# A change to a kernel

A Trainium2 kernel in raw Bass. Each change is traced through the code before it is run; then its result is given, and at the end why.

## The inputs

From the reference program:

~~~python
kernel_name = 'mk_decoder_preln_d1_seqx_r2_945b1c'
~~~

The reference program's inputs, by name, type and shape:

~~~text
x: float32 [4, 1024, 512]
ctx_1024: float32 [4, 64, 512]
mask_Bx1xSxS2_ik1: int32 [4, 1, 1024, 64]
L0_attn_W_qkv: float32 [512, 1536]
L0_attn_W_out: float32 [512, 512]
L0_attn_b_out: float32 [512]
L0_xattn_Wq: float32 [512, 512]
L0_xattn_bq: float32 [512]
L0_xattn_Wk: float32 [512, 512]
L0_xattn_bk: float32 [512]
L0_xattn_Wv: float32 [512, 512]
L0_xattn_bv: float32 [512]
L0_xattn_Wo: float32 [512, 512]
L0_ffn_w1: float32 [512, 2048]
L0_ffn_b1: float32 [2048]
L0_ffn_w2: float32 [2048, 512]
L0_ffn_b2: float32 [512]
~~~

## The kernel

This version passes the check below. Parts that the changes do not touch are left out, as marked.

~~~python
import concourse.bass as bass
from concourse import mybir
from contextlib import ExitStack
P = 128
BATCH, SEQ, E = 4, 1024, 512
EC = E // P
TILE = 512
NB = TILE // P
TILES = BATCH * SEQ // TILE
TILES_PER_BATCH = SEQ // TILE
KEYS = 64
HEADS, HEAD_DIM = 16, 32
PAIRS = HEADS // 2
# ... lines 14 to 22 left out
VALUE_BANK = (1, 2, 3, 4)
SCORE_BANK = (0, 1, 2, 3, 5, 6, 7, 0)
# ... lines 25 to 31 stand in the diff
    fp32, fp32r, i32 = mybir.dt.float32, mybir.dt.float32r, mybir.dt.int32
    ALU, ACT, AX = mybir.AluOpType, mybir.ActivationFunctionType, mybir.AxisListType
    def product(pe, out_ap, lhs, rhs, start, stop):
        pe.matmul(out_ap, lhs[1], rhs[0], start=start, stop=False)
        pe.matmul(out_ap, lhs[0], rhs[1], start=False, stop=False)
        return pe.matmul(out_ap, lhs[0], rhs[0], start=False, stop=stop)
    def f(ap):
        return ap.bitcast(fp32)
    def cols(n, width=P):
        return slice(n * width, (n + 1) * width)
    x_blocks = x.rearrange("b (n p) e -> (b n) p e", p=P)
    out_blocks = out.rearrange("b (n p) e -> (b n) p e", p=P)
    x2_dram = nc.dram_tensor("x2_dram", (TILES * NB, P, E), fp32).ap()
# ... lines 45 to 47 left out
    with whole:
        def names(stack):
            def sb(name, shape, dt=fp32):
                return stack.enter_context(nc.sbuf_tensor(name, shape, dt))
            def pair(name, shape):
                return sb(name + "_hi", shape, fp32r), sb(name + "_lo", shape, fp32r)
            def sem(name):
                return stack.enter_context(nc.semaphore(name))
            return sb, pair, sem
        def at(hl, *index):
            return tuple(part[(slice(None),) + index] for part in hl)
        sb, pair, sem = names(whole)
        bank = [whole.enter_context(nc.psum_tensor(f"bank{i}", [P, TILE], fp32)) for i in range(8)]
        ident = sb("ident", [P, P])
        resid = sb("resid", [P, 2, NB, E])
# ... lines 63 to 67 left out
        mv1, mv2, mv3 = sb("mv1", [P, NB, 2]), sb("mv2", [P, NB, 2]), sb("mv3", [P, NB, 2])
        ve1, ve2, ve3 = sb("ve1", [P, NB]), sb("ve2", [P, NB]), sb("ve3", [P, NB])
        rstd1, rstd2, rstd3 = sb("rstd1", [P, NB]), sb("rstd2", [P, NB]), sb("rstd3", [P, NB])
        minus_half = sb("minus_half", [P, NB])
        x_loaded = [sem(f"x_loaded{i}") for i in range(NB)]
        x2_stored = [sem(f"x2_stored{i}") for i in range(NB)]
        x2_loaded = [sem(f"x2_loaded{i}") for i in range(NB)]
        w1_loaded = [sem(f"w1_loaded{i}") for i in range(STAGES)]
        w2_loaded = [sem(f"w2_loaded{i}") for i in range(STAGES)]
        ln1, ln2, ln3 = (tuple(sem(f"{n}_{what}") for what in ("stats", "mv", "ve", "rstd", "ready"))
                         for n in ("ln1", "ln2", "ln3"))
        z1_ready, z2_ready, z3_ready = ln1[4], ln2[4], ln3[4]
        z1T_done, z1T_hi, z1T_lo = sem("z1T_done"), sem("z1T_hi"), sem("z1T_lo")
        z2T_done, z2T_hi, z2T_lo = sem("z2T_done"), sem("z2T_hi"), sem("z2T_lo")
        z3T_done, z3T_hi, z3T_lo = sem("z3T_done"), sem("z3T_hi"), sem("z3T_lo")
        filled = sem("filled")
        def chunks(ap):
            return ap.rearrange("p (c t) -> p c t", c=EC)
        def norm_stats(dve, rows_of, mv, ln, t):
            for i in range(NB):
                dve.bn_stats(stats[:, i, :], rows_of(i)).then_inc(ln[0], 1)
            dve.wait_ge(ln[0], NB * (t + 1))
            dve.nop(nofuse=True)
            for i in range(NB):
                dve.bn_aggr(mv[:, i, :], stats[:, i, :]).then_inc(ln[1], 1)
        def norm_rstd(pool, mv, ve, rstd, ln, t):
            pool.wait_ge(ln[1], NB * (t + 1))
            pool.nop(nofuse=True)
            pool.tensor_scalar(ve[:, :], mv[:, :, 1], LN_EPS, None, ALU.add).then_inc(ln[2], 1)
            pool.wait_ge(ln[2], t + 1)
            pool.tensor_tensor(rstd[:, :], ve[:, :], minus_half[:, :], ALU.pow).then_inc(ln[3], 1)
        def norm_rows(dve, rows_of, mv, rstd, ln, t):
            dve.wait_ge(ln[3], t + 1)
            for i in range(NB):
                dve.tensor_scalar(zn[:, i, :], rows_of(i), mv[:, i, 0:1], rstd[:, i:i + 1],
                                  ALU.subtract, ALU.mult).then_inc(ln[4], 1)
        def transposed_rows(pe, ready, t, i, to_bank, done):
            pe.wait_ge(ready, NB * t + i + 1)
            for c in range(EC):
                last = pe.transpose(bank[to_bank][:, cols(c)], zn[:, i, cols(c)], ident[:, :])
            last.then_inc(done, 1)
        def transpose_high(act, i, from_bank, done, made, t):
            act.wait_ge(done, NB * t + i + 1)
            act.activation(zT[0][:, :, cols(i)], chunks(bank[from_bank][:, :]), ACT.Copy).then_inc(made, 1)
        def transpose_low(dve, i, from_bank, hi_made, made, t):
            dve.wait_ge(hi_made, NB * t + i + 1)
            dve.tensor_tensor(zT[1][:, :, cols(i)], chunks(bank[from_bank][:, :]), f(zT[0][:, :, cols(i)]),
                              ALU.subtract).then_inc(made, 1)
        def load_ff_weights(sp, c):
            s = c % STAGES
            sp.dma_start(w1_raw[:, s, :, :], w1[:, cols(c)].rearrange("(c p) n -> p c n", p=P)
                         ).then_inc(w1_loaded[s], 16)
            sp.dma_start(w2_raw[:, s, :], w2[cols(c), :]).then_inc(w2_loaded[s], 16)
        def load_x2(sp, t, slot, i):
            sp.dma_start(resid[:, slot, i, :], x2_dram[t * NB + i, :, :]).then_inc(x2_loaded[i], 16)
        layer = ExitStack()
        with layer:
            sb, pair, sem = names(layer)
# ... lines 126 to 128 left out
            wo = pair("wo", [P, EC, E])
            x_in = sb("x_in", [P, NB, E])
            bq_col = sb("bq_col", [P, EC])
            bout_row = sb("bout_row", [P, E])
# ... lines 133 to 138 stand in the diff
            with setup:
                sb, pair, sem = names(setup)
                RAWS, PARTS = 2 * NB, 8
# ... lines 142 to 145 left out
                values = sb("values", [P, BATCH, E])
                bk_col = sb("bk_col", [P, EC])
                bv_row = sb("bv_row", [P, E])
                raw_loaded = [sem(f"raw_loaded{i}") for i in range(RAWS)]
                ctx_loaded, bias_loaded = sem("ctx_loaded"), sem("bias_loaded")
                split_hi, split_lo, split_lo_pool = sem("split_hi"), sem("split_lo"), sem("split_lo_pool")
                ctx_hi, ctx_lo = sem("ctx_hi"), sem("ctx_lo")
                shaped, part_used = sem("shaped"), sem("part_used")
# ... lines 154 to 160 stand in the diff
                for c in range(EC):
                    CHUNKS += [wqkvT[2 * E + c * P:2 * E + (c + 1) * P, :], woutT[cols(c), :]]
                CHUNKS += [w[cols(c), :] for w in (xwkT, xwvT, xwqT, xwoT) for c in range(EC)]
                FOLDED = 24
                TARGET = [at(part, n % PARTS) for n in range(FOLDED)]
                TARGET += [at(w, c) for w in (wq, wo) for c in range(EC)]
                with nc.Block() as block:
                    @block.sync
                    def _(sp):
# ... lines 170 to 182 left out
                        sp.wait_ge(keys_out, EC)
                        sp.dma_start(keys_dram.rearrange("b p n -> p b n"),
                                     keysT[:, :, :, :].rearrange("p b c k -> p b (c k)")).then_inc(kv_stored, 16)
# ... lines 186 to 192 stand in the diff
                            act.wait_ge(raw_loaded[n % RAWS], 16 * (n // RAWS + 1))
                            if PARTS <= n < FOLDED:
                                act.wait_ge(part_used, (n - PARTS) // 2 + 1)
                            act.activation(TARGET[n][0], raw(n), ACT.Copy).then_inc(split_hi, 1)
                        def evacuate_high(hl, banks, done, made):
                            act.wait_ge(done, 1)
                            for m in range(EC):
                                act.activation(hl[0][:, m, :], bank[banks + m][:, :], ACT.Copy).then_inc(made, 1)
# ... lines 201 to 215 left out
                        act.wait_ge(keys_done, 1)
                        for m in range(EC):
# ... lines 218 to 223 stand in the diff
                            dve.wait_ge(split_hi, n + 1)
                            dve.tensor_tensor(TARGET[n][1], raw(n), f(TARGET[n][0]), ALU.subtract
                                              ).then_inc(split_lo, 1)
                        def evacuate_low(hl, banks, hi, made):
                            for m in range(EC):
                                dve.wait_ge(hi, m + 1)
                                dve.tensor_tensor(hl[1][:, m, :], bank[banks + m][:, :], f(hl[0][:, m, :]),
# ... lines 231 to 243 left out
                        for i in range(NB):
                            dve.wait_ge(x_loaded[i], 16)
                        norm_stats(dve, lambda i: x_in[:, i, :], mv1, ln1, 0)
                        norm_rows(dve, lambda i: x_in[:, i, :], mv1, rstd1, ln1, 0)
                        dve.wait_ge(bias_loaded, 64)
                        dve.wait_ge(values_done, 1)
# ... lines 250 to 255 stand in the diff
                        pool.memset(causal[:, :], 0.0).then_inc(filled, 1)
                        pool.memset(minus_half[:, :], -0.5).then_inc(filled, 1)
# ... lines 258 to 260 left out
                        pool.affine_select(out=ident[:, :], in_=ident[:, :], compare_op=ALU.not_equal, fill=1.0,
                                           base=0, pattern=[[-1, P]], channel_multiplier=1).then_inc(shaped, 1)
                        pool.affine_select(out=causal[:, :], in_=causal[:, :], compare_op=ALU.is_ge, fill=MASKED,
                                           base=0, pattern=[[-1, P]], channel_multiplier=1).then_inc(shaped, 1)
                        norm_rstd(pool, mv1, ve1, rstd1, ln1, 0)
# ... lines 266 to 269 left out
                        pool.wait_ge(shaped, 2)
                        pool.wait_ge(split_lo_pool, len(CHUNKS) - FOLDED)
                    @block.tensor
                    def _(pe):
                        def fold(first_chunk, banks, done):
                            for c in range(EC):
                                n = first_chunk + 2 * c
                                pe.wait_ge(split_lo, n + 2)
                                for m in range(EC):
                                    last = product(pe, bank[banks + m][:, :], at(part, n % PARTS, cols(m)),
                                                   at(part, (n + 1) % PARTS), c == 0, c == EC - 1)
                                last.then_inc(part_used if c < EC - 1 else done, 1)
                                if c == EC - 1:
                                    pe.wait_ge(done, 1)
# ... lines 284 to 288 left out
                        for c in range(EC):
                            pe.wait_ge(split_lo, 16 + c + 1)
                            for m in range(EC):
                                last = product(pe, bank[m][:, 0:BATCH * KEYS], at(part, (16 + c) % PARTS, cols(m)),
                                               at(ctx2, c, slice(None), 0), c == 0, c == EC - 1)
                        last.then_inc(keys_done, 1)
                        pe.wait_ge(wvo_lo, EC)
                        for c in range(EC):
                            pe.wait_ge(split_lo, 20 + c + 1)
                            for b in range(BATCH):
# ... lines 299 to 304 stand in the diff
                yv = pair("yv", [P, EC, TILE])
                qo = pair("qo", [P, EC, TILE])
# ... lines 307 to 312 left out
                prob = sb("prob", [P, NB, P])
# ... lines 314 to 316 left out
                mask_loaded, mask_ready = sem("mask_loaded"), sem("mask_ready")
                y_done, s1_done, v_done, pT_done, pv_done = (
                    sem("y_done"), sem("s1_done"), sem("v_done"), sem("pT_done"), sem("pv_done"))
                q_done, s2_done, o_done, proj_done = sem("q_done"), sem("s2_done"), sem("o_done"), sem("proj_done")
                y_hi, v_hi, pT_hi, q_hi, o_hi = sem("y_hi"), sem("v_hi"), sem("pT_hi"), sem("q_hi"), sem("o_hi")
                y_lo, v_lo, pT_lo, q_lo, o_lo = sem("y_lo"), sem("v_lo"), sem("pT_lo"), sem("q_lo"), sem("o_lo")
                s1_masked, s1_max, s1_bias, s1_exp, s1_den, s1_rden, prob_ready = (
                    sem("s1_masked"), sem("s1_max"), sem("s1_bias"), sem("s1_exp"), sem("s1_den"),
                    sem("s1_rden"), sem("prob_ready"))
                s2_masked, attn_full, attn_lo = sem("s2_masked"), sem("attn_full"), sem("attn_lo")
                kv_loaded, kv_hi, kv_ready = sem("kv_loaded"), sem("kv_hi"), sem("kv_ready")
                x_biased, x1_ready, x2_ready = sem("x_biased"), sem("x1_ready"), sem("x2_ready")
# ... lines 329 to 338 left out
                def pipeline(engine, step):
                    step(0, None, 0)
                    step(1, 0, 1)
                    with engine.Fori(0, (TILES - 2) // 2) as n:
                        for u in range(2):
                            step(2 * n + u + 2, 2 * n + u + 1, u)
                    step(None, TILES - 1, 0)
                def first(t):
                    return isinstance(t, int) and t == 0
                with nc.Block() as block:
                    @block.sync
                    def _(sp):
# ... lines 351 to 354 left out
                        def load_kv(t):
                            batch = t // TILES_PER_BATCH
# ... lines 357 to 362 stand in the diff
                            for i in range(NB):
                                sp.wait_ge(x1_ready, NB * t + i + 1)
                                load_x(sp, t + 1, i)
                            sp.wait_ge(kv_ready, len(BLOCKS) * (t + 1))
# ... lines 367 to 377 stand in the diff
                            pool.wait_ge(attn_full, PAIRS * b + j + 1)
                            pool.tensor_tensor(attn[1][:, j % 4, :], act_in[:, j % 3, :], f(attn[0][:, j % 4, :]),
                                               ALU.subtract).then_inc(attn_lo, 1)
# ... lines 381 to 386 stand in the diff
                            if a is not None:
                                pool.wait_ge(z1_ready, NB * (a + 1))
                                for i in range(NB):
                                    pool.tensor_tensor(x_in[:, i, :], x_in[:, i, :], bout_row[:, :], ALU.add
                                                       ).then_inc(x_biased, 1)
                            if b is not None:
                                for j in range(4, 8):
# ... lines 394 to 401 stand in the diff
                        def y_high(a, m):
                            act.wait_ge(y_done, EC * a + m + 1)
                            act.activation(yv[0][:, m, :], bank[4 + m][:, :], ACT.Copy).then_inc(y_hi, 1)
                        def v_high(a, i):
                            act.wait_ge(v_done, NB * a + i + 1)
                            act.activation(yv[0][:, i, :], bank[VALUE_BANK[i]][:, :], ACT.Copy).then_inc(v_hi, 1)
                        def o_high(b, m):
                            act.wait_ge(o_done, EC * b + m + 1)
                            act.activation(qo[0][:, m, :], bank[OUT_BANK[m]][:, :], ACT.Copy).then_inc(o_hi, 1)
                        def silu(b, j):
                            act.wait_ge(s2_masked, PAIRS * b + j + 1)
                            act.activation(attn[0][:, j % 4, :], act_in[:, j % 3, :], ACT.Silu)
                            act.activation(act_in[:, j % 3, :], act_in[:, j % 3, :], ACT.Silu
                                           ).then_inc(attn_full, 1)
                        def step(a, b, par):
                            if b is not None:
# ... lines 418 to 420 left out
                                for m in range(EC):
# ... lines 422 to 428 stand in the diff
                                for j in range(4):
                                    silu(b, j)
                            if a is not None:
# ... lines 432 to 434 left out
                                for i in range(NB):
                                    act.activation(prob[:, i, :], prob[:, i, :], ACT.Exp, bias=nbias[:, i:i + 1],
                                                   scale=SELF_SCALE, accum_out=sums[:, i:i + 1]
                                                   ).then_inc(s1_exp, 1)
# ... lines 439 to 470 stand in the diff
                    @block.vector
                    def _(dve):
                        def low(hl, m, from_bank, hi_made, made, value):
                            dve.wait_ge(hi_made, value)
                            dve.tensor_tensor(hl[1][:, m, :], bank[from_bank][:, :], f(hl[0][:, m, :]),
                                              ALU.subtract).then_inc(made, 1)
                        def v_low(a, i):
                            low(yv, i, VALUE_BANK[i], v_hi, v_lo, NB * a + i + 1)
                        def o_low(b, m):
                            low(qo, m, OUT_BANK[m], o_hi, o_lo, EC * b + m + 1)
                        def q_low(b, m):
                            dve.wait_ge(q_hi, EC * b + m + 1)
                            dve.scalar_tensor_tensor(qo[1][:, m, :], bank[m][:, :], bq_col[:, m:m + 1],
                                                     f(qo[0][:, m, :]), ALU.add, ALU.subtract).then_inc(q_lo, 1)
                        def mask_scores(b, j):
                            dve.wait_ge(s2_done, PAIRS * b + j + 1)
                            if j >= 3:
                                dve.wait_ge(attn_lo, PAIRS * b + j - 2)
                            dve.scalar_tensor_tensor(act_in[:, j % 3, :], bank[SCORE_BANK[j]][:, :], CROSS_SCALE,
                                                     mask_f[:, :], ALU.mult, ALU.mult).then_inc(s2_masked, 1)
                        def x1_rows(i, par):
                            return resid[:, par, i, :]
                        def step(a, b, par):
                            if a is not None and not first(a):
                                for i in range(NB):
# ... lines 496 to 501 stand in the diff
                                                  ).then_inc(mask_ready, 1)
# ... lines 503 to 506 left out
                                q_low(b, 1)
# ... lines 508 to 517 stand in the diff
                                dve.wait_ge(mask_ready, b + 1)
                                for j in range(4):
                                    mask_scores(b, j)
                            if a is not None:
# ... lines 522 to 524 left out
                                for i in range(NB):
                                    dve.tensor_tensor(prob[:, i, :], bank[0][:, cols(i)], causal[:, :], ALU.add
                                                      ).then_inc(s1_masked, 1)
                                dve.wait_ge(s1_masked, NB * (a + 1))
                                dve.reduce_max(nmax[:, :], prob[:, :, :], AX.X, negate=True).then_inc(s1_max, 1)
# ... lines 530 to 532 left out
                                v_low(a, 0)
                                v_low(a, 1)
# ... lines 535 to 539 left out
                                for i in range(NB):
                                    dve.tensor_scalar(prob[:, i, :], prob[:, i, :], rden[:, i:i + 1], None, ALU.mult
# ... lines 542 to 559 stand in the diff
                                    dve.wait_ge(pv_done, NB * a + i + 1)
                                    if b is not None and not first(b):
                                        dve.wait_ge(x2_stored[i], 16 * b)
                                    dve.tensor_tensor(x1_rows(i, par), bank[BLOCK_BANK[i]][:, :], x_in[:, i, :],
                                                      ALU.add).then_inc(x1_ready, 1)
                                dve.wait_ge(x1_ready, NB * (a + 1))
# ... lines 566 to 571 left out
                                dve.nop(nofuse=True)
                                for i in range(NB):
# ... lines 574 to 586 stand in the diff
                                                  resid[:, 1 - par, i, :], ALU.add).then_inc(x2_ready, 1)
                            if b is not None:
                                for i in range(3):
                                    second_residual(i)
                            if a is not None:
                                for i in range(NB):
                                    transpose_low(dve, i, BLOCK_BANK[i], z2T_hi, z2T_lo, a)
                            if b is not None:
                                second_residual(3)
# ... lines 596 to 605 stand in the diff
                            project(VALUE_BANK[i], lambda c: at(zT, c, cols(i)), lambda c: at(wvo, c), v_done)
                        def cross_scores(m):
                            rows = [cols(n, 2 * HEAD_DIM) for n in range(2)]
                            for hl_k, hl_q in ((1, 0), (0, 1), (0, 0)):
                                for n, r in enumerate(rows):
                                    last = pe.matmul(bank[SCORE_BANK[2 * m + n]][:, :], kb[hl_k][r, m, :],
                                                     qo[hl_q][r, m, :], start=(hl_k, hl_q) == (1, 0),
                                                     stop=(hl_k, hl_q) == (0, 0))
                                    if (hl_k, hl_q) == (0, 0):
                                        last.then_inc(s2_done, 1)
                        def cross_output(b, m):
                            pe.wait_ge(attn_lo, PAIRS * b + 2 * m + 2)
                            for n in range(2):
                                j = 2 * m + n
                                last = product(pe, bank[OUT_BANK[m]][:, :], at(vb, j), at(attn, j % 4),
# ... lines 621 to 628 stand in the diff
                                for m in range(EC):
# ... lines 630 to 636 stand in the diff
                                pe.wait_ge(kv_ready, len(BLOCKS) * (b + 1))
                                for m in range(2):
                                    pe.wait_ge(q_lo, EC * b + 2 * m + 2)
                                    cross_scores(m)
                            if a is not None:
# ... lines 642 to 661 stand in the diff
                                    pe.wait_ge(s1_masked, NB * (a + 1))
# ... lines 663 to 676 stand in the diff
                                    pe.wait_ge(s2_masked, PAIRS * (b + 1))
                                for i in range(NB):
                                    if i >= 2:
# ... lines 680 to 696 stand in the diff
                                for i in range(NB):
                                    transposed_rows(pe, z2_ready, a, i, BLOCK_BANK[i], z2T_done)
# ... lines 699 to 702 left out
        with feed:
            sb, pair, sem = names(feed)
# ... lines 705 to 710 left out
            out_stored = [sem(f"out_stored{i}") for i in range(NB)]
            b_loaded, x2_biased = sem("b_loaded"), sem("x2_biased")
            w1_hi, w1_lo, w2_hi, w2_lo = sem("w1_hi"), sem("w1_lo"), sem("w2_hi"), sem("w2_lo")
            up_done, hid_full, hid_lo, out_ready = sem("up_done"), sem("hid_full"), sem("hid_lo"), sem("out_ready")
            down_done, rows_done = sem("down_done"), sem("rows_done")
            DOWNS = FC - 1
            def feed_tiles(engine, step):
                step(0, True, 0)
                with engine.Fori(0, (TILES - 2) // 2) as n:
                    for u in range(2):
                        step(2 * n + u + 1, True, 1 - u)
                step(TILES - 1, False, 1)
            def splits_weights(t):
                return isinstance(t, int) and t == 0
            with nc.Block() as block:
                @block.sync
                def _(sp):
                    def step(t, more, par):
                        if splits_weights(t):
                            sp.dma_start(b1_col[:, :], b1).then_inc(b_loaded, 16)
# ... lines 731 to 741 stand in the diff
                                load_x2(sp, t + 1, 1 - par, i)
                        for i in range(NB):
                            sp.wait_ge(out_ready, NB * t + i + 1)
                            sp.dma_start(out_blocks[t * NB + i, :, :], resid[:, par, i, :]
                                         ).then_inc(out_stored[i], 16)
                    feed_tiles(sp, step)
                    for i in range(NB):
                        sp.wait_ge(out_stored[i], 16 * TILES)
                @block.gpsimd
# ... lines 751 to 756 stand in the diff
                    def split_w2(c):
                        s = c % STAGES
# ... lines 759 to 762 left out
                                           ).then_inc(w2_lo, 1)
                    def step(t, more, par):
# ... lines 765 to 775 stand in the diff
                    def split_w1(c):
                        act.wait_ge(w1_loaded[c % STAGES], 16 * (c // STAGES + 1))
                        act.activation(w1p[0][:, :, cols(c)], w1_raw[:, c % STAGES, :, :], ACT.Copy
                                       ).then_inc(w1_hi, 1)
                    def step(t, more, par):
                        for c in range(FC):
                            if splits_weights(t) and c + 2 < FC:
# ... lines 783 to 786 left out
                            act.activation(hid[0][:, c % 4, :], bank[4 + c % 3][:, :], ACT.Gelu,
# ... lines 788 to 790 left out
                            act.activation(gelu_out[:, c % 2, :], bank[4 + c % 3][:, :], ACT.Gelu,
# ... lines 792 to 800 left out
                def _(dve):
                    def split_w1(c):
                        dve.wait_ge(w1_hi, c + 1)
                        dve.tensor_tensor(w1p[1][:, :, cols(c)], w1_raw[:, c % STAGES, :, :],
                                          f(w1p[0][:, :, cols(c)]), ALU.subtract).then_inc(w1_lo, 1)
                    def step(t, more, par):
                        for c in range(FC):
                            if splits_weights(t) and c + 2 < FC:
                                split_w1(c + 2)
                            if c == 8 and more:
                                for i in range(NB):
                                    dve.wait_ge(x2_loaded[i], 16 * (t + 2))
                                dve.nop(nofuse=True)
                                norm_stats(dve, lambda i: resid[:, 1 - par, i, :], mv3, ln3, t + 1)
                            if c == 12 and more:
                                dve.wait_ge(z3T_done, NB * (t + 1))
# ... lines 817 to 823 left out
                        dve.wait_ge(x2_biased, NB * (t + 1))
# ... lines 825 to 832 left out
                def _(pe):
                    def up(t, c):
# ... lines 835 to 838 left out
                        for k in range(EC):
                            last = product(pe, bank[4 + c % 3][:, :], at(w1p, k, cols(c)), at(zT, k),
                                           k == 0, k == EC - 1)
                        last.then_inc(up_done, 1)
                    def down(t, c):
# ... lines 844 to 848 left out
                        for i in range(NB):
                            last = product(pe, bank[i][:, :], at(hid, c % 4, cols(i)), at(w2p, c),
                                           c == 0, c == FC - 1)
                            if c == FC - 1:
                                last.then_inc(rows_done, 1)
                        if c < FC - 1:
                            last.then_inc(down_done, 1)
                    def next_rows(t, i):
                        transposed_rows(pe, z3_ready, t + 1, i, LN3_BANK[i], z3T_done)
                    def step(t, more, par):
                        pe.wait_ge(z3T_lo, NB * (t + 1))
# ... lines 860 to 902 left out
~~~

## The check

Each version is built for the chip and then run in the instruction-level simulator with its race detector on. The run must end, and the outputs must be finite and agree with the reference within bounds. A version can fail by a data race, a semaphore race, a deadlock, NaN or inf, wrong values, a read of memory that it has not written, or a refusal by the build. The simulator fills memory that was never written with NaN and refuses most reads of bytes that still belong to an earlier tile.

## Change 1, to the kernel above

~~~diff
--- before.py
+++ after.py
@@ -25,7 +25,7 @@
 OUT_BANK = (3, 4, 5, 1)
 BLOCK_BANK = (6, 7, 0, 2)
 PROJ_BANK = (3, 4, 5, 1)
-FIRST_BANK = (2, 6, 7, 0)
+FIRST_BANK = (4, 5, 6, 7)
 LN3_BANK = (7, 5, 6, 4)
 def decoder_layer_program(nc, x, ctxT, mask, wqkvT, woutT, b_out, xwqT, bq, xwkT, bk, xwvT, bv, xwoT,
                           w1, b1, w2, b2, out):
@@ -133,6 +133,7 @@
             causal = sb("causal", [P, P])
             kb = pair("kb", [P, EC, P])
             vb = pair("vb", [P, PAIRS, P])
+            kv_stored = sem("kv_stored")
             def load_x(sp, t, i):
                 sp.dma_start(x_in[:, i, :], x_blocks[t * NB + i, :, :]).then_inc(x_loaded[i], 16)
             setup = ExitStack()
@@ -154,7 +155,7 @@
                 wqk_done, wvo_done, keys_done, values_done = (
                     sem("wqk_done"), sem("wvo_done"), sem("keys_done"), sem("values_done"))
                 wqk_hi, wqk_lo, wvo_hi, wvo_lo = sem("wqk_hi"), sem("wqk_lo"), sem("wvo_hi"), sem("wvo_lo")
-                keys_out, values_out, kv_stored = sem("keys_out"), sem("values_out"), sem("kv_stored")
+                keys_out, values_out = sem("keys_out"), sem("values_out")
                 def raw(n):
                     return resid[:, n % RAWS // NB, n % NB, :]
                 CHUNKS = [wqkvT[h * E + c * P:h * E + (c + 1) * P, :] for c in range(EC) for h in (0, 1)]
@@ -186,7 +187,6 @@
                         sp.wait_ge(values_out, BATCH)
                         sp.dma_start(values_dram.rearrange("b p n -> p b n"), values[:, :, :]
                                      ).then_inc(kv_stored, 16)
-                        sp.wait_ge(kv_stored, 32)
                     @block.scalar
                     def _(act):
                         def split_high(n):
@@ -218,6 +218,8 @@
                             act.activation(keysT[:, :, m, :], bank[m][:, 0:BATCH * KEYS].rearrange(
                                 "p (b k) -> p b k", b=BATCH), ACT.Identity, bias=bk_col[:, m:m + 1]
                                 ).then_inc(keys_out, 1)
+                        for i in range(NB):
+                            transpose_high(act, i, i, z1T_done, z1T_hi, 0)
                     @block.vector
                     def _(dve):
                         def split_low(n):
@@ -250,6 +252,8 @@
                         for b in range(BATCH):
                             dve.tensor_tensor(values[:, b, :], bank[4 + b][:, :], bv_row[:, :], ALU.add
                                               ).then_inc(values_out, 1)
+                        for i in range(NB):
+                            transpose_low(dve, i, i, z1T_hi, z1T_lo, 0)
                     @block.gpsimd
                     def _(pool):
                         pool.memset(ident[:, :], 0.0).then_inc(filled, 1)
@@ -299,6 +303,10 @@
                                 last = product(pe, bank[4 + b][:, :], at(ctx2, c, b), at(part, (20 + c) % PARTS),
                                                c == 0, c == EC - 1)
                         last.then_inc(values_done, 1)
+                        pe.wait_ge(shaped, 2)
+                        pe.wait_ge(keys_out, EC)
+                        for i in range(NB):
+                            transposed_rows(pe, z1_ready, 0, i, i, z1T_done)
             both = ExitStack()
             with both:
                 sb, pair, sem = names(both)
@@ -357,6 +365,7 @@
                             sp.dma_start(keys_now[:, :, :].rearrange("p c k -> p (c k)"), keys_dram[batch, :, :]
                                          ).then_inc(kv_loaded, 16)
                             sp.dma_start(values_now[:, :], values_dram[batch, :, :]).then_inc(kv_loaded, 16)
+                        sp.wait_ge(kv_stored, 32)
                         load_kv(0)
                         load_mask(0)
                         with sp.Fori(0, TILES - 1) as t:
@@ -367,11 +376,11 @@
                             load_kv(t + 1)
                             sp.wait_ge(mask_ready, t + 1)
                             load_mask(t + 1)
+                        for i in range(NB):
+                            sp.wait_ge(x1_ready, NB * (TILES - 1) + i + 1)
+                            sp.dma_start(x_in[:, i, :], x2_dram[i, :, :]).then_inc(x_loaded[i], 16)
                         for c in range(STAGES):
                             load_ff_weights(sp, c)
-                        for i in range(NB):
-                            sp.wait_ge(x2_stored[i], 16 * (TILES - 1))
-                            load_x2(sp, 0, 0, i)
                     @block.gpsimd
                     def _(pool):
                         def silu_low(b, j):
@@ -381,6 +390,8 @@
                         def step(a, b, par):
                             if a is not None and not first(a):
                                 norm_rstd(pool, mv1, ve1, rstd1, ln1, a)
+                            if a is None:
+                                norm_rstd(pool, mv3, ve3, rstd3, ln3, 0)
                             if b is not None:
                                 for j in range(4):
                                     silu_low(b, j)
@@ -394,8 +405,6 @@
                                     silu_low(b, j)
                             if a is not None:
                                 norm_rstd(pool, mv2, ve2, rstd2, ln2, a)
-                            else:
-                                norm_rstd(pool, mv3, ve3, rstd3, ln3, 0)
                         pipeline(pool, step)
                     @block.scalar
                     def _(act):
@@ -422,7 +431,7 @@
                                     act.wait_ge(q_done, EC * b + m + 1)
                                     act.activation(qo[0][:, m, :], bank[m][:, :], ACT.Identity,
                                                    bias=bq_col[:, m:m + 1]).then_inc(q_hi, 1)
-                            if a is not None:
+                            if a is not None and not first(a):
                                 for i in range(NB):
                                     transpose_high(act, i, 4 + i, z1T_done, z1T_hi, a)
                             if b is not None:
@@ -439,32 +448,31 @@
                                 v_high(a, 0)
                                 v_high(a, 1)
                             if b is not None:
+                                if a is None:
+                                    for i in range(NB):
+                                        transpose_high(act, i, FIRST_BANK[i], z3T_done, z3T_hi, 0)
                                 o_high(b, 0)
                                 o_high(b, 1)
-                                for j in range(4, 8):
-                                    silu(b, j)
-                            if a is not None:
-                                v_high(a, 2)
+                                silu(b, 4)
+                                silu(b, 5)
+                            if a is not None:
                                 act.wait_ge(pT_done, a + 1)
                                 act.activation(probT[0][:, :], bank[1][:, :], ACT.Copy).then_inc(pT_hi, 1)
+                            if b is not None:
+                                silu(b, 6)
+                                silu(b, 7)
+                            if a is not None:
+                                v_high(a, 2)
                                 v_high(a, 3)
-                            else:
-                                transpose_high(act, 0, FIRST_BANK[0], z3T_done, z3T_hi, 0)
                             if b is not None:
                                 o_high(b, 2)
-                                if a is None:
-                                    transpose_high(act, 1, FIRST_BANK[1], z3T_done, z3T_hi, 0)
                                 o_high(b, 3)
-                            for i in range(NB) if a is not None else (2, 3):
-                                if a is not None:
+                            if a is not None:
+                                for i in range(NB):
                                     transpose_high(act, i, BLOCK_BANK[i], z2T_done, z2T_hi, a)
-                                else:
-                                    transpose_high(act, i, FIRST_BANK[i], z3T_done, z3T_hi, 0)
                             if b is not None:
                                 for i in range(NB):
                                     act.wait_ge(x2_ready, NB * b + i + 1)
-                                    if a is None:
-                                        act.wait_ge(x2_loaded[i], 16)
                                     act.dma_start(x2_dram[b * NB + i, :, :], resid[:, 1 - par, i, :]
                                                   ).then_inc(x2_stored[i], 16)
                         pipeline(act, step)
@@ -496,6 +504,10 @@
                                     dve.wait_ge(x_loaded[i], 16 * (a + 1))
                                 dve.nop(nofuse=True)
                                 norm_stats(dve, lambda i: x_in[:, i, :], mv1, ln1, a)
+                            if a is None:
+                                for i in range(NB):
+                                    dve.wait_ge(x_loaded[i], 16 * (TILES + 1))
+                                norm_stats(dve, lambda i: x_in[:, i, :], mv3, ln3, 0)
                             if b is not None:
                                 dve.wait_ge(mask_loaded, 32 * (b + 1))
                                 dve.tensor_scalar(mask_f[:, :], mask_i[:, :], 0.0, None, ALU.not_equal
@@ -508,10 +520,13 @@
                             if a is not None and not first(a):
                                 dve.wait_ge(z2T_done, NB * a)
                                 norm_rows(dve, lambda i: x_in[:, i, :], mv1, rstd1, ln1, a)
+                            if a is None:
+                                dve.wait_ge(z2T_done, NB * TILES)
+                                norm_rows(dve, lambda i: x_in[:, i, :], mv3, rstd3, ln3, 0)
                             if b is not None:
                                 q_low(b, 2)
                                 q_low(b, 3)
-                            if a is not None:
+                            if a is not None and not first(a):
                                 for i in range(NB):
                                     transpose_low(dve, i, 4 + i, z1T_hi, z1T_lo, a)
                             if b is not None:
@@ -542,18 +557,20 @@
                                                       ).then_inc(prob_ready, 1)
                             else:
                                 for i in range(NB):
-                                    dve.wait_ge(x2_loaded[i], 16)
-                                norm_stats(dve, lambda i: resid[:, 0, i, :], mv3, ln3, 0)
+                                    transpose_low(dve, i, FIRST_BANK[i], z3T_hi, z3T_lo, 0)
                             if b is not None:
                                 o_low(b, 0)
                                 o_low(b, 1)
-                                for j in range(4, 8):
+                                for j in range(4, 7):
                                     mask_scores(b, j)
                             if a is not None:
-                                v_low(a, 2)
                                 dve.wait_ge(pT_hi, a + 1)
                                 dve.tensor_tensor(probT[1][:, :], bank[1][:, :], f(probT[0][:, :]), ALU.subtract
                                                   ).then_inc(pT_lo, 1)
+                            if b is not None:
+                                mask_scores(b, 7)
+                            if a is not None:
+                                v_low(a, 2)
                                 v_low(a, 3)
                                 dve.wait_ge(x_biased, NB * (a + 1))
                                 for i in range(NB):
@@ -574,13 +591,8 @@
                                     dve.bn_aggr(mv2[:, i, :], stats[:, i, :]).then_inc(ln2[1], 1)
                                 norm_rows(dve, lambda i: x1_rows(i, par), mv2, rstd2, ln2, a)
                             else:
-                                norm_rows(dve, lambda i: resid[:, 0, i, :], mv3, rstd3, ln3, 0)
-                                transpose_low(dve, 0, FIRST_BANK[0], z3T_hi, z3T_lo, 0)
                                 o_low(b, 2)
-                                transpose_low(dve, 1, FIRST_BANK[1], z3T_hi, z3T_lo, 0)
                                 o_low(b, 3)
-                                transpose_low(dve, 2, FIRST_BANK[2], z3T_hi, z3T_lo, 0)
-                                transpose_low(dve, 3, FIRST_BANK[3], z3T_hi, z3T_lo, 0)
                             def second_residual(i):
                                 dve.wait_ge(proj_done, NB * b + i + 1)
                                 dve.tensor_tensor(resid[:, 1 - par, i, :], bank[PROJ_BANK[i]][:, :],
@@ -596,10 +608,8 @@
                         pipeline(dve, step)
                     @block.tensor
                     def _(pe):
-                        def project(to_bank, lhs, rhs, done, before_last=None):
+                        def project(to_bank, lhs, rhs, done):
                             for c in range(EC):
-                                if c == EC - 1 and before_last is not None:
-                                    pe.wait_ge(*before_last)
                                 last = product(pe, bank[to_bank][:, :], lhs(c), rhs(c), c == 0, c == EC - 1)
                             last.then_inc(done, 1)
                         def value_rows(i):
@@ -621,8 +631,12 @@
                                                n == 0, n == 1)
                             last.then_inc(o_done, 1)
                         def output_rows(b, i):
-                            project(PROJ_BANK[i], lambda c: at(qo, c, cols(i)), lambda c: at(wo, c), proj_done,
-                                    (o_lo, EC * (b + 1)) if i == 0 else None)
+                            for c in range(EC):
+                                if i == 0 and c > 0:
+                                    pe.wait_ge(o_lo, EC * b + c + 1)
+                                last = product(pe, bank[PROJ_BANK[i]][:, :], at(qo, c, cols(i)), at(wo, c),
+                                               c == 0, c == EC - 1)
+                            last.then_inc(proj_done, 1)
                         def step(a, b, par):
                             if b is not None:
                                 pe.wait_ge(z2T_lo, NB * (b + 1))
@@ -630,7 +644,7 @@
                                     if m == 1 and not first(b):
                                         pe.wait_ge(x2_ready, NB * b)
                                     project(m, lambda c: at(wq, c, cols(m)), lambda c: at(zT, c), q_done)
-                            if a is not None:
+                            if a is not None and not first(a):
                                 for i in range(NB):
                                     transposed_rows(pe, z1_ready, a, i, 4 + i, z1T_done)
                             if b is not None:
@@ -642,20 +656,23 @@
                                 pe.wait_ge(z1T_lo, NB * (a + 1))
                                 for m in range(EC):
                                     project(4 + m, lambda c: at(wqk, c, cols(m)), lambda c: at(zT, c), y_done)
+                                if b is not None:
+                                    pe.wait_ge(s2_masked, PAIRS * b + 4)
+                                value_rows(0)
                                 pe.wait_ge(y_lo, EC * (a + 1))
-                                if b is not None:
-                                    pe.wait_ge(s2_masked, PAIRS * b + 1)
                                 for i in range(NB):
                                     for c in range(EC):
                                         last = product(pe, bank[0][:, cols(i)], at(yv, c, cols(i)),
                                                        at(zT, c, cols(i)), c == 0, c == EC - 1)
                                 last.then_inc(s1_done, 1)
-                                if b is not None:
-                                    pe.wait_ge(s2_masked, PAIRS * b + 3)
-                                value_rows(0)
                                 value_rows(1)
-                            if b is not None:
+                            else:
+                                for i in range(NB):
+                                    transposed_rows(pe, z3_ready, 0, i, FIRST_BANK[i], z3T_done)
                                 pe.wait_ge(s2_masked, PAIRS * b + 4)
+                            if b is not None:
+                                if a is None:
+                                    pe.wait_ge(z3T_lo, NB)
                                 cross_output(b, 0)
                                 cross_output(b, 1)
                                 if a is not None:
@@ -663,14 +680,14 @@
                                 cross_scores(2)
                                 cross_scores(3)
                             if a is not None:
+                                pe.wait_ge(prob_ready, NB * (a + 1))
+                                pe.wait_ge(v_lo, NB * a + 2)
+                                for i in range(NB):
+                                    last = pe.transpose(bank[1][:, cols(i)], prob[:, i, :], ident[:, :])
+                                last.then_inc(pT_done, 1)
                                 if b is not None:
                                     pe.wait_ge(o_lo, EC * b + 2)
                                 value_rows(2)
-                                pe.wait_ge(prob_ready, NB * (a + 1))
-                                pe.wait_ge(v_lo, NB * a + 2)
-                                for i in range(NB):
-                                    last = pe.transpose(bank[1][:, cols(i)], prob[:, i, :], ident[:, :])
-                                last.then_inc(pT_done, 1)
                                 value_rows(3)
                                 pe.wait_ge(pT_lo, a + 1)
                                 if b is not None:
@@ -680,17 +697,9 @@
                                         pe.wait_ge(v_lo, NB * a + i + 1)
                                     product(pe, bank[BLOCK_BANK[i]][:, :], at(probT, cols(i)), at(yv, i), True, True
                                             ).then_inc(pv_done, 1)
-                            else:
-                                transposed_rows(pe, z3_ready, 0, 0, FIRST_BANK[0], z3T_done)
                             if b is not None:
                                 cross_output(b, 2)
-                                if a is None:
-                                    transposed_rows(pe, z3_ready, 0, 1, FIRST_BANK[1], z3T_done)
                                 cross_output(b, 3)
-                                if a is None:
-                                    transposed_rows(pe, z3_ready, 0, 2, FIRST_BANK[2], z3T_done)
-                                    transposed_rows(pe, z3_ready, 0, 3, FIRST_BANK[3], z3T_done)
-                                pe.wait_ge(o_lo, EC * b + 3)
                                 for i in range(3):
                                     output_rows(b, i)
                             if a is not None:
@@ -731,11 +740,15 @@
                             sp.dma_start(b2_row[:, :], b2.partition_broadcast(P)).then_inc(b_loaded, 16)
                             for i in range(NB):
                                 sp.wait_ge(x2_stored[i], 16 * TILES)
-                                load_x2(sp, 1, 1, i)
+                                load_x2(sp, 0, 0, i)
                             for c in range(STAGES, FC):
                                 sp.wait_ge(w1_lo, c - STAGES + 1)
                                 sp.wait_ge(w2_lo, c - STAGES + 1)
                                 load_ff_weights(sp, c)
+                                if c == 6:
+                                    sp.wait_ge(x2_biased, NB)
+                                    for i in range(NB):
+                                        load_x2(sp, 1, 1, i)
                         elif more:
                             for i in range(NB):
                                 sp.wait_ge(out_stored[i], 16 * t)
@@ -751,6 +764,9 @@
                 def _(pool):
                     def add_bias(t, slot):
                         pool.wait_ge(z3_ready, NB * (t + 1))
+                        if splits_weights(t):
+                            for i in range(NB):
+                                pool.wait_ge(x2_loaded[i], 16)
                         for i in range(NB):
                             pool.tensor_tensor(resid[:, slot, i, :], resid[:, slot, i, :], b2_row[:, :], ALU.add
                                                ).then_inc(x2_biased, 1)
@@ -765,11 +781,12 @@
                         if splits_weights(t):
                             for c in range(FC):
                                 split_w2(c)
+                                if c == 3:
+                                    add_bias(0, 0)
                         if more:
                             norm_rstd(pool, mv3, ve3, rstd3, ln3, t + 1)
                             add_bias(t + 1, 1 - par)
                     pool.wait_ge(b_loaded, 32)
-                    add_bias(0, 0)
                     feed_tiles(pool, step)
                 @block.scalar
                 def _(act):
~~~

### Trace

1. Hunks in order.
- FIRST_BANK becomes (4,5,6,7).
- `kv_stored` moves to the layer scope. Its wait leaves the setup block and stands before `load_kv(0)`.
- Setup gains tile 0's z1 transposes into banks 0..3, with zT high and low parts.
- SP's tail loads `x2_dram[i]` into `x_in` on `x_loaded`. The old `load_x2(sp, 0, 0, i)` moves to the feed block, and tile 1's load moves to c == 6.
- Pool moves norm_rstd for ln3 to the start of the last step.
- ACT reorders silu, pT, v and o, and z3 transposes come early. DVE does likewise, taking ln3 from `x_in`.
- PE: `value_rows(0)` goes before the scores, the pT transposes go before `value_rows(2)`, z3 transposes come early, and o_lo waits become per c.
- Feed: `add_bias(0, 0)` goes after `split_w2(3)` with an x2_loaded wait.

2. Trips: TILES = 8. `pipeline` runs (0,None,0), (1,0,1), then a=2..7 with b=1..6, then (None,7,0).

3. Setup transposes. Are banks 0..3 free? The keys product fills them, ACT's keys_out reads them, and PE has `pe.wait_ge(keys_out, EC)`. `ident` is covered by `pe.wait_ge(shaped, 2)`, and zn by z1_ready 1..4. ACT waits z1T_done 1..4 and DVE waits z1T_hi 1..4. Order on PE: values_done is incremented before keys_out is waited, and ACT's keys_out needs keys_done from PE, which is incremented earlier still. No cycle. The counters reach 4, so a=1 needs z1T_done 5..8, which agrees with the skipped a=0. Step (0,None) then meets `z1T_lo` 4.

4. The removed SP wait. Two store DMAs read `keysT` and `values`, which belong to the setup stack, and these bytes return to the pool for yv, qo, attn, act_in, masks, prob. Which new write can precede kv_stored 32? Mask loads and kv loads come behind SP's wait. act_in and attn follow mask_ready, hence mask_loaded, hence SP's wait. yv and prob writes in step 0 do not follow SP. By printed shapes yv and qo fill the first 32 KiB. `part` has 8 slots in two parts, 32 KiB if each slot is one row chunk of E, and ctx2 adds about 16 KiB, so with a stack layout yv lies under `part`, not under `values`. For `prob` (2 KiB) the place depends on left-out lines 142-145 and 307-312. keysT and values span roughly 48 to 64 KiB, and prob comes after yv, qo, and probably attn, act_in and masks, near or past 62 KiB. This stays open; the deciding lines are left out.

5. `value_rows(0)` before the scores. Bank 1 held score 1. `pe.wait_ge(s2_masked, PAIRS * b + 4)` covers banks 0..3, and DVE does masks 0..3 before its y work, so there is no cycle. Does v_high(a,0) overwrite `yv[0][:, 0, :]` while the scores still read yv? v_done 1 no longer implies the scores. On ACT, v_high(a,0) stands after the Exp activations on `prob`, whose input comes from DVE after s1_done, though the exact wait is in left-out lines 432-434. DVE's v_low(a,0) stands after `dve.wait_ge(s1_masked, NB * (a + 1))`. Both are then ordered.

6. The middle of a step, a=2, b=1. PE: cross_output 0,1 (banks 3,4), scores 4..7 (banks 5,6,7,0), then prob_ready, v_lo 10, pT into bank 1. v_lo 10 means value 0 has left bank 1. value_rows(2) into bank 3 waits o_lo 6, which covers bank 4 as well. ACT: o_high 0,1, silu 4,5, pT high, silu 6,7, v_high 2,3. DVE: o_low 0,1, masks 4,5,6, pT low, mask 7, v_low 2,3. Mask 6 needs attn_lo 8+4, mask 7 needs 8+5, which pool gives after silu(4). silu(5) needs only s2_masked 14. pT_done needs nothing later than prob_ready and v_lo 10. No cycle. act_in slot 0 for j=6 was used by j=3, freed by attn_lo 12.

7. Block outputs: s2_masked PAIRS*(b+1) covers banks 6,7,0; bank 2 held value 1, covered by v_lo. cross_output 3 takes bank 1 after pT_lo. These close.

8. `output_rows(b, 0)`, c=0, has no o_lo wait. With a present, o_lo EC*b+2 was waited. With a None, only cross_output(b,2) at attn_lo 8b+6 stands before it. That needs silu(5), hence s2_masked 8b+6, and mask 5 follows o_low 0 and 1 in DVE's FIFO, while silu(4) follows o_high 0,1 on ACT. The passing `silu` also lets one increment cover an earlier same-engine instruction. c=1,2,3 wait o_lo 2,3,4 past EC*b. Bank 5 for i=2 comes after o_lo 4. Ordered.

9. The last step. SP waits x1_ready 28+i+1 and reads tile 0 of x2_dram. Was its store complete? DVE waited `x2_stored[i], 16 * b` = 96 before x1 of tile 7, which covers tiles 0..5, and the seventh store is not yet issued then. x_in row i has had its last read by that x1 add. x_loaded[i] total: 8 loads plus one, 144 = 16*(TILES+1). Right.

10. ln3 there: stats is free since ln2's rstd was waited. Pool's norm_rstd is first in its step, so rstd3 arrives. zn is guarded by z2T_done 32. Transposes use banks 4..7: bank 4,5 projections were read before `x2_ready` NB*b, bank 6,7 before z2T_lo. zT is rewritten after z3T_done, behind the q products in PE order. PE then waits z3T_lo 4 before bank 4 and scores 5,6,7. ACT does silu 0..3 and then transposes; DVE masks 0..3, then lows. No cycle.

11. Feed. Slot 0 reload waits x2_stored 128. Pool's add_bias waits x2_loaded 16, then SP at c == 6 waits x2_biased 4 and loads slot 1, whose last store was also within the 128. x2_loaded reaches 32 for DVE's c == 8. Pool needs only chunks up to 3, loaded already. STAGES is left out; the c == 6 branch needs STAGES ≤ 6, likely as the loads prefetch only a few chunks. b2_row is covered by b_loaded 32.

12. No certain fault appears. The riskiest access is a step 0 write, `prob` above all, over setup bytes that the kv store DMA still reads; the chief line limiting it is `sp.wait_ge(kv_stored, 32)`, which orders everything behind mask and kv loads but not prob. A data race is the rival outcome; the forecast leans to a pass.

Verdict before the run: it passes the check (chance of passing: 62 in 100).

### Result

The version failed with a data race.

~~~text
RaceCondition: Single-core race (core 0)
WRITE(prob) without proper synchronization with prior op READ(values) that updates kv_stored to 32, but this WRITE only waited on kv_stored >= 0. The prior op is SDMA packets on HWDGE queue of SP (qSPDynamicHW) engines 0,1,2,3,4,5,6,7,8,9,10,11,12,13,14,15 (#42 on engine 0).
Prior Instruction I-120 :  SP DMACopy wait:S[values_out]>=4 out=[dt.float32@values_dram_set:[[512, 128], [65536, 4], [1, 512]]] in=[dt.float32@values_set:[[2048, 128], [512, 4], [1, 512]]] queue=qSPDynamicHW mode=Copy oob_is_err=True cce_op=AluOpType.bypass single_packet=False ant_dge_precooked=True  update:S[kv_stored]+=16
Current Instruction I-1421 : DVE TensorTensor wait:S[s1_done]>=1 out=[dt.float32@prob_set:[[512, 128], [1, 128]]] in=[dt.float32@bank0_set:[[512, 128], [1, 128]], dt.float32@causal_set:[[128, 128], [1, 128]]] op=AluOpType.add  update:S[s1_masked]++1
~~~

## Trying a fix

Steps 4 and 12 of the trace name this access but leave it open. I-120 is SP's store of `values`, which raises `kv_stored` to 32. I-1421 is DVE's first add into `prob`; it waits for `s1_done` 1 and has seen `kv_stored` 0. Removing `sp.wait_ge(kv_stored, 32)` from setup lets the block end with that store in flight, and the bytes of `values` are then reused. The moved wait orders only SP and what follows its mask and kv loads. Tile 0's scores need neither. A repair can order DVE's write behind both stores, so 32. A wait just before the first `prob` add does that and leaves the y work free. Later step 0 softmax, `probT` and value writes follow from this add, and step 1's tiles come after them.

~~~diff
--- before.py
+++ after.py
@@ -539,4 +539,6 @@
                                 dve.wait_ge(s1_done, a + 1)
                                 for i in range(NB):
+                                    if first(a) and i == 0:
+                                        dve.wait_ge(kv_stored, 32)
                                     dve.tensor_tensor(prob[:, i, :], bank[0][:, cols(i)], causal[:, :], ALU.add
                                                       ).then_inc(s1_masked, 1)
~~~

Both stores were issued in setup and wait for nothing in this block, so 32 arrives and no cycle forms. DVE waits once, and later `prob` writers inherit the order. The earlier `yv` writes were not reported, so they likely lie clear of `keysT` and `values`. The risk is a hidden second fault in the reordered last step or in the feed, such as the `output_rows` read without its first `o_lo` wait, or left-out STAGES. A pass is more likely. Chance of passing: 77 in 100.

The patched version passed the check.

The run confirms that ordering DVE's first `prob` add behind `kv_stored` 32 removes the race and builds no deadlock; the patched version was not run on a chip. The patch cures the reported fault and gives up only the overlap of that add, and of what follows from it, with the two stores. The earlier `yv` writes of step (0, None), those of the y work, still have no printed order behind the stores and rest on layout, which the try could only call likely.

## Why change 1 failed

The deciding rule, from the Trainium skill's DMA page, is that only the full completion count shows a DMA is done. Before the change, SP's wait stood last in its setup block, so that block could not finish before both stores had landed. A chip lacks this order too, so `values_dram` could receive attention scores. Whether timing ever lets that happen is not run.

The trace in hindsight. Step 4 found the right hazard and wrote "prob writes in step 0 do not follow SP", then left it open over addresses. Step 12 leaned to a pass although it admitted that `sp.wait_ge(kv_stored, 32)` does not order `prob`.

The size estimate was weak as well. Step 4 gave `keysT` and `values` "roughly 48 to 64 KiB", but by the printed uses of `keysT` and the printed shape of `values` they take 4 + 8 = 12 KiB, not 16. Its place for `prob`, "near or past 62 KiB", rested on unprinted buffers.

The printed code already showed the missing order: the wait left the block that guards the whole stack's release, and no printed wait in step (0, None) on ACT, DVE or PE descends from `kv_stored`. An unordered reuse whose overlap could not be ruled out should have outweighed a pass.

Step 8 says that with a None only `cross_output(b,2)` stands before `output_rows(b, 0)`; `cross_output(b, 3)` stands there too, which leaves its conclusion intact.

To carry over. When a DMA completion wait moves out of the block that ends a buffer stack's life, check for each engine that its writes to the next stack over bytes that the DMA still uses are ordered behind that semaphore, by its own wait or through another engine's. A wait on the issuing engine holds another engine only where that engine waits for something that follows it.
